# A change to a kernel

A Trainium2 kernel in raw Bass. Each change is traced through the code before it is run; then its result is given, and at the end why.

## The inputs

From the reference program:

~~~python
kernel_name = 'mk_decoder_postln_d1_seqx_r8_95b9ea'
~~~

The reference program's inputs, by name, type and shape:

~~~text
x: float32 [16, 56, 256]
ctx_2048: float32 [16, 1500, 256]
mask_BxS2_ik0: int32 [16, 1500]
L0_attn_Wq: float32 [256, 256]
L0_attn_bq: float32 [256]
L0_attn_Wk: float32 [256, 128]
L0_attn_bk: float32 [128]
L0_attn_Wv: float32 [256, 128]
L0_attn_bv: float32 [128]
L0_attn_Wo: float32 [256, 256]
L0_attn_bo: float32 [256]
L0_attn_Wr: float32 [256, 16]
L0_attn_br: float32 [16]
L0_xattn_Wq: float32 [256, 256]
L0_xattn_bq: float32 [256]
L0_xattn_Wk: float32 [256, 256]
L0_xattn_bk: float32 [256]
L0_xattn_Wv: float32 [256, 256]
L0_xattn_bv: float32 [256]
L0_xattn_Wo: float32 [256, 256]
L0_xattn_bo: float32 [256]
L0_xattn_ln_gamma: float32 [256]
L0_xattn_ln_beta: float32 [256]
L0_xattn_residual_scale: float32 []
L0_ffn_weight_up: float32 [1024, 256]
L0_ffn_weight_down: float32 [256, 1024]
L0_ffn_norm_weight: float32 [256]
L0_ffn_gamma: float32 [256]
~~~

## The kernel

This version passes the check below. Parts that the changes do not touch are left out, as marked.

~~~python
from contextlib import ExitStack
import numpy as np
import concourse.bass as bass
from concourse import mybir
F32 = mybir.dt.float32
F32R = mybir.dt.float32r
BF16 = mybir.dt.bfloat16
I32 = mybir.dt.int32
ALU = mybir.AluOpType
ACT = mybir.ActivationFunctionType
AX = mybir.AxisListType
B, SEQ, D = 16, 56, 256
CTX = 1500
NH, HD = 16, 16
NKV = 8
HID = 1024
TOPK = SEQ // 2
TILES = B // 2
G3 = 4
GROUPS = TILES // G3
SLOT = 64
KD = D // 128
CT = 125
NT = CTX // CT
NCH = 3
CH = CTX // NCH
TPC = NT // NCH
QUAD = 4 * SEQ
# ... lines 29 to 34 left out
MAGIC = 1.5 * 2.0 ** 23
QB = 127.0
R_BQK, R_BO1, R_BO2, R_LNG, R_LNB, R_NW, R_FG = 0, 384, 640, 896, 1152, 1408, 1664
R_ALL = 1920
C_BV1, C_BQ2, C_BK2, C_BV2, C_BR, C_RS = 0, 2, 6, 8, 10, 11
# ... lines 40 to 45 stand in the diff
    shape = list(ap.shape)
    shape[axis] = n
    return ap.to_broadcast(shape)
def build(nc, x, xT, ctxT, mask, w_qk, w_v, w_r, w_o, w_q2, w_k2, w_v2, w_o2, w_up, w_down,
          rows, cols, consts, out):
    with ExitStack() as ctx:
        def sb(name, shape, dt=F32):
            return ctx.enter_context(nc.sbuf_tensor(name, shape, dt))
        def sem(name):
            return ctx.enter_context(nc.semaphore(name))
        SC = ctx.enter_context(nc.psum_tensor("SC", [128, 2, 2, 512], F32))
        ACC = ctx.enter_context(nc.psum_tensor("ACC", [128, 2, 512], F32))
        W0 = ctx.enter_context(nc.psum_tensor("W0", [128, 512], F32))
        W1 = ctx.enter_context(nc.psum_tensor("W1", [128, 512], F32))
        W = [W0, W1]
        Wb = [w[:, :].bitcast(BF16) for w in W]
        kc = sb("kc", [128, K_ALL])
# ... lines 63 to 67 left out
        rc = sb("rc", [128, R_ALL])
        cc = sb("cc", [128, C_ALL])
        ident_b = sb("ident_b", [128, 128], BF16)
        ones = sb("ones", [128, 64])
        ones_b = sb("ones_b", [128, 64], BF16)
        half = sb("half", [128, G3])
        mark = sb("mark", [1, 2])
        pbuf = sb("pbuf", [128, 4 * 2 * HQ])
        wqk, wv, wr, wo, wq2 = (
            pbuf[:, KD * o:KD * (o + n)].rearrange("p (k n) -> p k n", k=KD)
            for o, n in ((0, 384), (384, 128), (512, 32), (544, D), (800, 512)))
        wo2 = sb("wo2", [128, KD, D])
        wk_hi = sb("wk_hi", [128, KD, D], F32R)
        wk_lo = sb("wk_lo", [128, KD, D], F32R)
        wv_hi = sb("wv_hi", [128, KD, D], F32R)
        wv_lo = sb("wv_lo", [128, KD, D], F32R)
        wup = sb("wup", [128, KD, HID], BF16)
        wdn = sb("wdn", [128, HID // 128, D], F32R)
        wsum = sb("wsum", [128, 2])
        wscale = sb("wscale", [128, 2])
# ... lines 88 to 90 left out
        rs = sb("rs", [128, 1])
        mscale = sb("mscale", [CT, B * NT])
        mbias = sb("mbias", [CT, B * NT])
        x1_all = sb("x1_all", [128, TILES, D])
        q2_all = sb("q2_all", [128, TILES, 4, 128])
        oT_all = q2_all[:, :, 0:KD, :].rearrange("p t j n -> p j t n")
# ... lines 97 to 109 left out
        pT = sb("pT", [128, NKV, 128])
        vbd = sb("vbd", [128, 2, NKV, 32])
        raw = [v2[i][:, :, :].rearrange("p a n -> p (a n)") for i in range(2)]
        at = [0]
        def cut(n):
            i, o = at[0] // (NT * D), at[0] % (NT * D)
            if o + n > NT * D:
                i, o = i + 1, 0
            at[0] = i * NT * D + o + n
            return raw[i][:, o:o + n]
        early_at = [0]
        def cut_early(n):
            early_at[0] += n
            assert early_at[0] <= 8 * CTX
            return early[:, early_at[0] - n:early_at[0]]
# ... lines 125 to 151 left out
        T1[0].kbd, T1[0].pT, T1[0].vbd = kbd, pT, vbd
        T1[1].kbd = cut_early(2 * NKV * SEQ).rearrange("p (b n) -> p b n", b=2)
        T1[1].pT = cut_early(NKV * 128).rearrange("p (g n) -> p g n", g=NKV)
        T1[1].vbd = cut_early(2 * NKV * 32).rearrange("p (b g n) -> p b g n", b=2, g=NKV)
        er = cut(64)
        sg = [cut(SEQ + 4) for _ in range(3)]
        m8 = cut(8)
        negm = sb("negm", [128, SEQ], BF16)
        drop = cut_early(NH * SEQ // 2).bitcast(BF16).rearrange("p (h k) -> p h k", h=NH)
# ... lines 161 to 175 stand in the diff
        wk_raw, wv_raw = (raw[0][:, 2 * HID + 512 * i:2 * HID + 512 * i + 512] for i in range(2))
        mski = kbd[0:CT, 0, 0:B * NT].bitcast(I32)
        accm, denm = kbd[:, 0, :], kbd[:, 1, :]
        acc_own, den_own, rec_own = (
            pT[:, :, :].rearrange("p g n -> p (g n)")[:, 128 * i:128 * i + 2 * SEQ] for i in range(3))
# ... lines 181 to 248 left out
        v_ready = sem("v_ready")
# ... lines 250 to 260 left out
        den_read = sem("den_read")
        den_folded = sem("den_folded")
        rec_ready = sem("rec_ready")
        o2_ready = sem("o2_ready")
# ... lines 265 to 271 stand in the diff
        xqT_ready = sem("xqT_ready")
        xqT_copied = sem("xqT_copied")
        up_ready = sem("up_ready")
        z_ready = sem("z_ready")
# ... lines 276 to 279 left out
        dn_ready = sem("dn_ready")
        dn_read = sem("dn_read")
# ... lines 282 to 284 left out
        def _(sp):
            sp.dma_start(kc[:, :], consts).then_inc(const_in, 16)
            sp.dma_start(cc[:, :], cols).then_inc(const_in, 16)
            sp.dma_start(rc[:, :], rows.partition_broadcast(128)).then_inc(const_in, 16)
# ... lines 289 to 293 left out
            sp.dma_start(wo2[:, :, :], w_o2.rearrange("(k p) n -> p k n", p=128)).then_inc(wself_in, 16)
# ... lines 295 to 341 left out
        def _(te):
# ... lines 343 to 347 left out
            def stage1(r, u, phase):
# ... lines 349 to 394 left out
                elif phase == 4:
                    te.wait_ge(pTa_copied, t + 1)
                    te.wait_ge(pTb_copied, t + 1)
                    for g in range(NKV):
                        for b in range(2):
                            c = 128 * (g // 4) + SLOT * b
                            mm = te.matmul(m.W[0][32 * (g % 4):32 * (g % 4) + 32, c:c + SLOT], m.vbd[:, b, g, :],
                                           m.pT[:, g, SLOT * b:SLOT * b + SLOT], start=True, stop=True)
                    mm.then_inc(oT_ready, 1)
                elif phase == 5:
                    te.wait_ge(oT_copied, t * 2 + 2)
                    for k in range(KD):
                        mm = te.matmul(m.W[1][:, 0:D], m.oT[:, k, :], wo[:, k, :], start=k == 0, stop=k == KD - 1)
                    mm.then_inc(o1_ready, 1)
                elif phase == 6:
                    te.wait_ge(x1_ready, t * 2 + 2)
                    for j in range(KD):
                        mm = te.transpose(m.W[0][:, 128 * j:128 * j + 128], m.y1[:, 128 * j:128 * j + 128], ident)
                    mm.then_inc(x1T_ready, 1)
                elif phase == 7:
                    te.wait_ge(x1T_copied, t + 1)
                    for q in range(4):
                        for k in range(KD):
                            mm = te.matmul(m.W[1][:, 128 * q:128 * q + 128], wq2[:, k, 128 * q:128 * q + 128],
                                           m.x1T[:, k, :], start=k == 0, stop=k == KD - 1)
                    mm.then_inc(q2_ready, 1)
# ... lines 421 to 424 left out
            def pair(r, more):
# ... lines 426 to 435 left out
                stage1(0, u, 0)
            with te.Fori(0, TILES // 2 - 1) as r:
                pair(r, True)
# ... lines 439 to 445 stand in the diff
                    te.wait_ge(chi_ready, m * NCH + (c + 1))
                    te.wait_ge(clo_ready, m * NCH + (c + 1))
                if r < 2:
                    if not first:
                        te.wait_ge(v_ready, m * NT + (TPC * c + r - 1))
                    n = 0
                    for wi, ci in three:
                        w = (wk_hi, wk_lo)[wi]
                        for kk in range(KD):
                            mm = te.matmul(W[r][:, 0:CH], w[:, kk, 128 * r:128 * r + 128],
                                           cparts[ci][:, c, kk, :], start=n == 0, stop=n == 5)
                            n += 1
                    mm.then_inc(w_ready[r], 1)
                else:
                    for bank in range(2):
                        i = 2 * (r - 2) + bank
                        if r == 2:
                            te.wait_ge(k_ready, m * (2 * NCH) + (2 * c + bank + 1))
                        else:
# ... lines 465 to 470 stand in the diff
                            for kk in range(KD):
                                mm = te.matmul(W[bank][0:CT, 0:D], cparts[ci][:, c, kk, CT * i:CT * i + CT],
                                               w[:, kk, :], start=n == 0, stop=n == 5)
                                n += 1
                        mm.then_inc(w_ready[bank], 1)
            def scores(n, par, i, prev):
# ... lines 477 to 482 left out
                for q in range(4):
                    for part in range(2):
                        mm = te.matmul(SC[0:CT, i % 2, q // 2, QUAD * (q % 2):QUAD * (q % 2) + QUAD],
                                       kst[par][:, q, CT * i:CT * i + CT], qbd[par][part][:, q, :, :],
                                       start=part == 0, stop=part == 1)
                mm.then_inc(s2_ready, 1)
            def weigh(n, par, i, prev=False):
                te.wait_ge(p2_clip, n * NT + (i + 1))
                te.wait_ge(v_ready, n * NT + (i + 1))
                if i == 0 and prev:
                    te.wait_ge(acc_read, n)
                for q in range(4):
                    mm = te.matmul(ACC[64 * (q % 2):64 * (q % 2) + 64, q // 2, 0:QUAD],
                                   v2[par][0:CT, i, 64 * q:64 * q + 64],
                                   p2[i % 3][:, QUAD * q:QUAD * q + QUAD],
                                   start=i == 0, stop=i == NT - 1)
                mm.then_inc(pv_done, 1)
            def denominators(n, project):
                te.wait_ge(p2_added, n * (NT - 1) + (NT - 1))
                if project:
                    te.wait_ge(v_ready, n * NT + (2 * NT + 1))
                for q in range(4):
# ... lines 505 to 540 stand in the diff
                    te.wait_ge(h_ready, g * G3 + (i - 1))
                for j in range(2):
                    for k in range(KD):
                        mm = te.matmul(SC[:, i % 2, j, :], xqT[:, i, k, :], wup[:, k, 512 * j:512 * j + 512],
                                       start=k == 0, stop=k == KD - 1)
                mm.then_inc(up_ready, 1)
            def turn(g, i):
                te.wait_ge(h_ready, g * G3 + (i + 1))
                for hh in range(2):
                    if i >= 1:
                        te.wait_ge(hTlo_ready, g * (2 * G3) + (2 * i + hh - 1))
                    for k in range(4):
                        mm = te.transpose(ACC[:, hh, 128 * k:128 * k + 128],
                                          th[i][:, 512 * hh + 128 * k:512 * hh + 128 * k + 128], ident)
                    mm.then_inc(hT_ready, 1)
            def down(g, i):
                if i >= 2:
                    te.wait_ge(dn_read, g * G3 + (i - 1))
                for part, ready in ((0, hThi_ready), (1, hTlo_ready)):
                    for hh in range(2):
                        te.wait_ge(ready, g * (2 * G3) + (2 * i + hh + 1))
                        for k in range(4 * hh, 4 * hh + 4):
                            mm = te.matmul(W[i % 2][:, 0:D], hT[i % 2][part][:, k, :],
# ... lines 564 to 576 stand in the diff
                        for k in range(KD):
                            o = 128 * (KD * (i % 2) + k)
                            mm = te.transpose(Wb[pair][:, o:o + 128], xq[:, i, 128 * k:128 * k + 128], ident_b[:, :])
                    mm.then_inc(xqT_ready, 1)
# ... lines 581 to 588 left out
        def _(se):
            def stage1(r, u, phase):
                t, m = r * 2 + u, T1[u]
                if phase == 0:
                    se.wait_ge(rv_ready, t + 1)
# ... lines 594 to 596 left out
                elif phase == 1:
                    se.wait_ge(qT_ready, t + 1)
                    se.copy(m.qT.rearrange("p j n -> p (j n)"), m.W[0][:, 0:256]).then_inc(qT_copied, 1)
                elif phase == 2:
                    se.wait_ge(s1_sub, t * 2 + 2)
                    se.activation(m.pe3, m.pe3, ACT.Exp, scale=SCALE).then_inc(p1_exp, 1)
# ... lines 603 to 605 left out
                elif phase == 4:
                    se.wait_ge(oT_ready, t + 1)
                    for j in range(2):
                        se.activation(m.oT[:, j, :], m.W[0][:, 128 * j:128 * j + 128], ACT.Identity,
                                      bias=cc[:, C_BV1 + j:C_BV1 + j + 1]).then_inc(oT_copied, 1)
# ... lines 611 to 613 left out
                elif phase == 6:
                    se.wait_ge(q2_ready, t + 1)
                    for q in range(4):
                        se.activation(q2_all[:, bass.ds(t, 1), q, :].rearrange("p o n -> p (o n)"),
                                      m.W[1][:, 128 * q:128 * q + 128], ACT.Identity,
                                      bias=cc[:, C_BQ2 + q:C_BQ2 + q + 1]).then_inc(q2_copied, 1)
            se.wait_ge(set_cols, 2)
            def pair(r, more):
# ... lines 622 to 635 left out
            def evacuate(m, par, k, item0, item1):
                c, r = k // TPC, k % TPC
                if r < 2:
                    bank, item = ((0, item0 + (3 * c + 1)), (1, item1 + (3 * c + 1)))[r]
                    se.wait_ge(w_ready[bank], item)
                    for h in range(2):
                        se.activation(kst[par][64 * h:64 * h + 64, 2 * r + h, CH * c:CH * c + CH],
                                      W[bank][64 * h:64 * h + 64, 0:CH], ACT.Identity,
                                      bias=cc[64 * h:64 * h + 64, C_BK2 + r:C_BK2 + r + 1])\
                          .then_inc(khi_ready, 1)
                else:
                    for bank, item in ((0, item0), (1, item1)):
# ... lines 648 to 654 stand in the diff
                    se.wait_ge(p2_added, n * (NT - 1) + max(i - 3, 1))
                elif prev:
                    se.wait_ge(pv_done, n * NT + (i - 2))
                    se.wait_ge(p2_added, n * (NT - 1) + (i - 2))
                col = n * NT + i
                se.activation(p2[i % 3].rearrange("p (a n) -> p a n", a=2),
                              SC[0:CT, i % 2, :, 0:HQ], ACT.Exp,
                              bias=mbias[:, bass.ds(col, 1)], scale=mscale[:, bass.ds(col, 1)])\
# ... lines 663 to 671 stand in the diff
            for k in range(NT):
# ... lines 673 to 690 stand in the diff
                            Wb[pair][:, 0:512]).then_inc(xqT_copied, 1)
                for i in range(G3 + 1):
# ... lines 693 to 699 stand in the diff
                        for hh in range(2):
                            se.wait_ge(hT_ready, g * (2 * G3) + (2 * (i - 1) + hh + 1))
                            se.copy(hT[(i - 1) % 2][0][:, 4 * hh:4 * hh + 4, :].rearrange("p k n -> p (k n)"),
                                    ACC[:, hh, :]).then_inc(hThi_ready, 1)
        @block.gpsimd
        def _(ge):
            ge.memset(ones[:, :], 1.0).then_inc(set_ones, 1)
            ge.memset(ones_b[:, :], 1.0).then_inc(set_ones, 1)
            ge.memset(half[:, :], -0.5).then_inc(set_ones, 1)
            ge.wait_ge(set_ones, 3)
            def dropped(r):
                ge.wait_ge(negm_ready, r + 1)
                ge.tensor_tensor(drop, spread(negm[:, :], 1, NH), spread(dh, 2, SEQ), ALU.mult)\
                  .then_inc(drop_ready, 1)
            def root(r):
                for u in range(2):
                    ge.wait_ge(y1_veps, r * 2 + (u + 1))
                    ge.tensor_tensor(T1[u].rstd, T1[u].veps, half[:, 0:1], ALU.pow).then_inc(y1_rstd, 1)
            dropped(0)
            with ge.Fori(0, TILES // 2 - 1) as r:
                root(r)
                dropped(r + 1)
            root(TILES // 2 - 1)
            def split_low(m, par, c):
# ... lines 724 to 731 stand in the diff
                        split_low(n + 2, par, 0)
                    if i == 8 and prep1:
                        split_low(n + 2, par, 1)
                    if i >= 1:
                        ge.wait_ge(p2_clip, n * NT + (i + 1))
                        if i == 1:
                            ge.wait_ge(den_ready, n + 1)
                        if i >= 2:
                            ge.wait_ge(p2_added, n * (NT - 1) + (i - 1))
                        first = p2[0] if i == 1 else psum2
                        ge.tensor_tensor(psum2, first, p2[i % 3], ALU.add)\
                          .then_inc(p2_added, 1)
            for c in range(NCH):
# ... lines 745 to 759 stand in the diff
            ve.tensor_copy(ident_b[:, :], ident)
            ve.memset(mark[:, :], 0.0)
            ve.tensor_scalar(nbr[:, :], cc[:, C_BR:C_BR + 1], -1.0, None, ALU.mult).then_inc(set_cols, 1)
            ve.tensor_scalar(rs[:, :], cc[:, C_RS:C_RS + 1], 0.0, 0.3, ALU.max, ALU.min).then_inc(set_cols, 1)
            ve.tensor_scalar(mbias[:, :], mski, 0.5, None, ALU.is_gt).then_inc(set_mask, 1)
            ve.wait_ge(set_mask, 1)
            ve.tensor_scalar(mscale[:, :], mbias[:, :], SCALE, None, ALU.mult)
            ve.tensor_scalar(mbias[:, :], mbias[:, :], CLIP, -CLIP, ALU.mult, ALU.add).then_inc(set_mask, 1)
            for hi, lo, r, arrived in ((wk_hi, wk_lo, wk_raw, wk_in), (wv_hi, wv_lo, wv_raw, wv_in)):
# ... lines 769 to 771 left out
                ve.wait_ge(wkv_split, 1 if r is None else (1 if hi is wk_hi else 3))
                ve.tensor_tensor(lo[:, :, :], r, hi[:, :, :].bitcast(F32), ALU.subtract).then_inc(wkv_split, 1)
# ... lines 774 to 778 left out
            ve.tensor_scalar(wscale[:, :], W0[:, 0:2], 1.0 / (D * HID), 1e-8, ALU.mult, ALU.max)\
              .then_inc(wq_mean, 1)
            ve.wait_ge(wq_mean, 1)
            ve.reciprocal(winv[:, :], wscale[:, :]).then_inc(wq_inv, 1)
            ve.tensor_scalar(sgam[:, :], rc[:, R_FG:R_FG + D], wscale[:, 1:2], None, ALU.mult)
            ve.wait_ge(wq_inv, 1)
            for i, (r, o) in enumerate(((up_raw, wup), (down_raw, wdn))):
                ve.tensor_scalar(r, r, winv[:, i:i + 1], MAGIC, ALU.mult, ALU.add).then_inc(wq_scaled, 1)
                ve.wait_ge(wq_scaled, i + 1)
                ve.tensor_scalar(r, r, -MAGIC, 1.0, ALU.add, ALU.min).then_inc(wq_round, 1)
                ve.wait_ge(wq_round, i + 1)
                ve.tensor_scalar(o[:, :, :].rearrange("p k n -> p (k n)"), r, -1.0, None, ALU.max)\
                  .then_inc(wq_done, 1)
            def wait_apart(semaphore, value):
                ve.wait_ge(semaphore, value)
                ve.tensor_copy(mark[:, 1:2], mark[:, 0:1])
            def stage1(r, u, phase):
                t, m = r * 2 + u, T1[u]
                if phase == 0:
                    ve.wait_ge(qk_ready, t + 1)
                    ve.tensor_tensor(m.qk, m.P[0][:, 0:384], rc[:, R_BQK:R_BQK + 384], ALU.add).then_inc(qk_biased, 1)
                    ve.wait_ge(qk_biased, t + 1)
# ... lines 801 to 803 left out
                    ve.tensor_tensor(c3, q3, spread(cos, 1, 24), ALU.mult).then_inc(rope_cos, 1)
# ... lines 805 to 811 left out
                    ve.tensor_tensor(m.qkr, m.qkr, m.rcos, ALU.add).then_inc(roped, 1)
                elif phase == 1:
                    ve.wait_ge(er_ready, t + 1)
                    for b in range(2):
                        ve.tensor_tensor(
# ... lines 817 to 819 left out
                            spread(spread(dj, 2, HD), 1, NKV), ALU.mult).then_inc(vbd_ready, 1)
                elif phase == 2:
                    ve.wait_ge(x_in[u], r * 16 + 16)
                    ve.tensor_tensor(m.xb, m.xt, rc[:, R_BO1:R_BO1 + D], ALU.add).then_inc(xb_ready, 1)
# ... lines 824 to 939 left out
            def finish(n, t, b, part):
# ... lines 941 to 943 left out
                elif part == 1:
# ... lines 945 to 947 left out
                    only_own(denm, W0[:, 0:HQ].rearrange(h4, a=2, h=4)).then_inc(den_read, 1)
                    wait_apart(den_read, n + 1)
                    fold(den_own, denm).then_inc(den_folded, 1)
                elif part == 2:
                    ve.wait_ge(den_folded, n + 1)
                    ve.reciprocal(rec_own, den_own).then_inc(rec_ready, 1)
                else:
                    ve.wait_ge(acc_folded, n + 1)
                    ve.wait_ge(rec_ready, n + 1)
                    ve.tensor_tensor(oT_all[:, :, bass.ds(t, 1), SLOT * b:SLOT * b + SEQ].rearrange(
                                         "p a o q -> p (a o) q"),
# ... lines 959 to 965 stand in the diff
                if i == 0 and next0:
                    split_high(n + 1, 1 - b, 2)
                if i == 4 and next1:
                    split_high(n + 2, b, 0)
                if i == 8 and next1:
                    split_high(n + 2, b, 1)
                if next0:
                    if 5 <= i < 9:
                        queries(n + 1, t if b == 0 else t + 1, 1 - b, 1 - b, i - 5)
                    keys_low(n + 1, 1 - b, i)
# ... lines 976 to 987 stand in the diff
                queries(0, 0, 0, 0, s)
            for k in range(NT):
                keys_low(0, 0, k)
            for c in range(2):
                ve.wait_ge(v_ready, TPC * (c + 1))
# ... lines 993 to 1068 stand in the diff
                        ve.scalar_tensor_tensor(th[i].rearrange("p (a n) -> p a n", a=2),
                                                th[i].rearrange("p (a n) -> p a n", a=2), 1.0,
                                                SC[:, i % 2, :, :], ALU.add, ALU.mult).then_inc(h_ready, 1)
                    if 1 <= i <= G3:
                        hi, lo = hT[(i - 1) % 2]
                        if i >= 3:
                            ve.wait_ge(dn_ready, g * G3 + (i - 2))
                        for hh in range(2):
                            ks = slice(4 * hh, 4 * hh + 4)
                            ve.wait_ge(hThi_ready, g * (2 * G3) + (2 * (i - 1) + hh + 1))
                            ve.tensor_tensor(lo[:, ks, :].rearrange("p k n -> p (k n)"), ACC[:, hh, :],
                                             hi[:, ks, :].bitcast(F32).rearrange("p k n -> p (k n)"),
# ... lines 1081 to 1102 stand in the diff
    import concourse.bacc as bacc
    from concourse.bass_utils import run_bass_kernel_spmd
    a = {k: np.asarray(v) for k, v in inputs.items()}
    def padded(rows):
        o = np.zeros((B, SLOT, rows.shape[-1]), np.float32)
        o[:, :SEQ] = rows
        return o.reshape(TILES, 2 * SLOT, rows.shape[-1])
    order = np.concatenate([np.arange(HD) + HD * h for j in range(2) for h in range(j, NH, 2)])
    x = padded(a["x"])
    quads = np.concatenate([np.arange(64 * q, 64 * q + 64) for q in range(4) for _ in range(2)])
# ... lines 1113 to 1169 left out
~~~

## The check

Each version is built for the chip and then run in the instruction-level simulator with its race detector on. The run must end, and the outputs must be finite and agree with the reference within bounds. A version can fail by a data race, a semaphore race, a deadlock, NaN or inf, wrong values, a read of memory that it has not written, or a refusal by the build. The simulator fills memory that was never written with NaN and refuses most reads of bytes that still belong to an earlier tile.

## Change 1, to the kernel above

~~~diff
--- before.py
+++ after.py
@@ -40,6 +40,9 @@
 C_ALL = 12
 K_ID, K_D8, K_D4, K_DJ, K_DH, K_COS, K_SIN = 0, 128, 136, 140, 142, 158, 174
 K_ALL = 190
+FRONT_AT = 6
+FRONT_OPS = 21
+POWER_OPS = (3, 9, 12)
 LAG = 4
 def spread(ap, axis, n):
     ap = ap.unsqueeze(axis)
@@ -161,15 +164,24 @@
         at[0] = 0
         early_at[0] = 0
         wide = G3 * D
-        oTb = cut_early(KD * G3 * 128).rearrange("p (j n) -> p j n", j=KD)
-        xb3, dl, x2, xn = (cut_early(wide).rearrange("p (i n) -> p i n", i=G3) for _ in range(4))
+        xb3, x2 = (cut_early(wide).rearrange("p (i n) -> p i n", i=G3) for _ in range(2))
         xq = cut_early(wide // 2).bitcast(BF16).rearrange("p (i n) -> p i n", i=G3)
         xqT = cut_early(wide // 2).bitcast(BF16).rearrange("p (i j n) -> p i j n", i=G3, j=KD)
         th = [cut_early(HID) for _ in range(G3)]
         stats3 = cut(6 * G3).rearrange("p (i n) -> p i n", i=G3)
         mv3 = cut(2 * G3).rearrange("p (i n) -> p i n", i=G3)
-        ssq3, eps3, rstd3, amax3, rmax3, s5 = (cut(G3) for _ in range(6))
-        bo2rs = cut(D)
+        eps3, rstd3 = (cut(G3) for _ in range(2))
+        xq_all = sb("xq_all", [128, TILES, D], BF16)
+        s5_all = sb("s5_all", [128, TILES])
+        oTb = sb("oTb", [128, KD, 128])
+        f_small = sb("f_small", [128, 13])
+        f_stats, f_mv = f_small[:, 0:6], f_small[:, 6:8]
+        f_eps, f_rstd, f_ssq, f_amax, f_rmax = (f_small[:, 8 + i:9 + i] for i in range(5))
+        pT_flat = pT[:, :, :].rearrange("p g n -> p (g n)")
+        vbd_flat = vbd[:, :, :, :].rearrange("p b g n -> p (b g n)")
+        f_dl, f_xb = pT_flat[:, 3 * 128:3 * 128 + D], pT_flat[:, 3 * 128 + D:3 * 128 + 2 * D]
+        f_x2, f_xn = vbd_flat[:, 0:D], vbd_flat[:, D:2 * D]
+        bo2rs = sb("bo2rs", [128, D])
         hT = [[c[:, :, :, :].rearrange("p c k n -> p (c k n)")[:, HID * i:HID * i + HID].rearrange(
             "p (k n) -> p k n", k=8) for c in (chi, clo)] for i in range(2)]
         up_raw, down_raw = (raw[i][:, 0:2 * HID] for i in range(2))
@@ -265,7 +277,11 @@
         bo2_scaled = sem("bo2_scaled")
         o3_biased = sem("o3_biased")
         d3_ready = sem("d3_ready")
-        d3_steps = sem("d3_steps")
+        d3_read = sem("d3_read")
+        f3_steps = sem("f3_steps")
+        x2_ready = sem("x2_ready")
+        x2_stats = sem("x2_stats")
+        x2_aggr = sem("x2_aggr")
         v3_ready = sem("v3_ready")
         pow_done = sem("pow_done")
         xq_ready = sem("xq_ready")
@@ -439,7 +455,7 @@
             pair(TILES // 2 - 1, False)
             three = ((0, 0), (0, 1), (1, 0))
             cparts = (chi, clo)
-            def kv_piece(m, k, prev=False):
+            def kv_piece(m, k, prev=False, front=None):
                 c, r = k // TPC, k % TPC
                 first = isinstance(m, int) and m == 0 and c == 0
                 if r == 0:
@@ -465,6 +481,8 @@
                             te.wait_ge(v_ready, m * NT + (TPC * c + bank + 1))
                         if r == 3 and c == 0 and bank == 0 and prev:
                             te.wait_ge(den_read, m - 1)
+                        if k == 7 and bank == 0 and front is not None:
+                            te.wait_ge(d3_read, front + 1)
                         n = 0
                         for wi, ci in three:
                             w = (wv_hi, wv_lo)[wi]
@@ -505,36 +523,46 @@
                     mm = te.matmul(W0[64 * (q % 2):64 * (q % 2) + 64, QUAD * (q // 2):QUAD * (q // 2) + QUAD],
                                    ones[0:CT, :], psum2[:, QUAD * q:QUAD * q + QUAD], start=True, stop=True)
                 mm.then_inc(den_ready, 1)
-            def step(n, par, i, project, prev):
+            def out_project(tile):
+                te.wait_ge(o3_biased, tile * 2 + 2)
+                for k in range(KD):
+                    mm = te.matmul(W0[:, 0:D], oTb[:, k, :], wo2[:, k, :], start=k == 0, stop=k == KD - 1)
+                mm.then_inc(d3_ready, 1)
+            def step(n, par, i, project, prev, front=None):
                 scores(n, par, i, prev)
                 if project:
-                    kv_piece(n + 1, i, prev)
+                    kv_piece(n + 1, i, prev, front)
                 if i >= 2:
                     weigh(n, par, i - 2, prev)
                 elif prev:
                     weigh(n - 1, 1 - par, NT - 2 + i)
                 if i == 2 and prev:
                     denominators(n - 1, project)
-            def batch(n, par, project, project_next):
+                if i == 6 and front is not None:
+                    te.wait_ge(v_ready, n * NT + (NT + 5))
+                    out_project(front)
+            def batch(n, par, project, project_next, front=None):
                 for i in range(LAG, NT):
-                    step(n, par, i, project, True)
+                    step(n, par, i, project, True, front)
                 for i in range(LAG):
                     step(n + 1, 1 - par, i, project_next, True)
             for k in range(NT):
                 kv_piece(0, k)
             for i in range(LAG):
                 step(0, 0, i, True, False)
-            with te.Fori(0, TILES - 1) as t:
-                batch(t * 2, 0, True, True)
+            batch(0, 0, True, True)
+            batch(1, 1, True, True)
+            with te.Fori(1, TILES - 1) as t:
+                batch(t * 2, 0, True, True, front=t - 1)
                 batch(t * 2 + 1, 1, True, True)
-            batch(B - 2, 0, True, False)
+            batch(B - 2, 0, True, False, front=TILES - 2)
             for i in range(LAG, NT):
                 step(B - 1, 1, i, False, True)
             weigh(B - 1, 1, NT - 2)
             weigh(B - 1, 1, NT - 1)
             denominators(B - 1, False)
-            te.wait_ge(o2_ready, B)
             te.wait_ge(wq_done, 2)
+            out_project(TILES - 1)
             def up(g, i):
                 te.wait_ge(xqT_copied, g * 2 + (i // 2 + 1))
                 if i >= 2:
@@ -564,13 +592,6 @@
                                            wdn[:, k, :], start=part == 0 and k == 0, stop=part == 1 and k == 7)
                 mm.then_inc(dn_ready, 1)
             with te.Fori(0, GROUPS) as g:
-                te.wait_ge(o3_biased, g * 2 + 2)
-                for i in range(G3):
-                    for k in range(KD):
-                        mm = te.matmul(SC[:, 0, i // 2, D * (i % 2):D * (i % 2) + D],
-                                       oTb[:, k, 128 * i:128 * i + 128], wo2[:, k, :],
-                                       start=k == 0, stop=k == KD - 1)
-                mm.then_inc(d3_ready, 1)
                 for pair in range(2):
                     te.wait_ge(xq_ready, g * 2 + (pair + 1))
                     for i in (2 * pair, 2 * pair + 1):
@@ -648,7 +669,12 @@
                         se.wait_ge(w_ready[bank], item + (3 * c + r))
                         se.copy(v2[par][0:CT, TPC * c + 2 * (r - 2) + bank, :], W[bank][0:CT, 0:D])\
                           .then_inc(v_ready, 1)
-            def step(n, par, i, project, prev):
+            def bias_sums(tile):
+                se.wait_ge(o2_ready, tile * 2 + 2)
+                for j in range(KD):
+                    se.activation(oTb[:, j, :], oT_all[:, j, bass.ds(tile, 1), :].rearrange("p o n -> p (o n)"),
+                                  ACT.Identity, bias=cc[:, C_BV2 + j:C_BV2 + j + 1]).then_inc(o3_biased, 1)
+            def step(n, par, i, project, prev, front=None):
                 se.wait_ge(s2_ready, n * NT + (i + 1))
                 if i >= 3:
                     se.wait_ge(pv_done, n * NT + (i - 2))
@@ -663,9 +689,11 @@
                   .then_inc(p2_exp, 1)
                 if project:
                     evacuate(n + 1, 1 - par, i, n * 9 + 9, n * 9 + 9)
-            def batch(n, par, project, project_next):
+                if i == 4 and front is not None:
+                    bias_sums(front)
+            def batch(n, par, project, project_next, front=None):
                 for i in range(LAG, NT):
-                    step(n, par, i, project, True)
+                    step(n, par, i, project, True, front)
                 for i in range(LAG):
                     step(n + 1, 1 - par, i, project_next, True)
             se.wait_ge(set_mask, 2)
@@ -673,18 +701,16 @@
                 evacuate(0, 0, k, 0, 0)
             for i in range(LAG):
                 step(0, 0, i, True, False)
-            with se.Fori(0, TILES - 1) as t:
-                batch(t * 2, 0, True, True)
+            batch(0, 0, True, True)
+            batch(1, 1, True, True)
+            with se.Fori(1, TILES - 1) as t:
+                batch(t * 2, 0, True, True, front=t - 1)
                 batch(t * 2 + 1, 1, True, True)
-            batch(B - 2, 0, True, False)
+            batch(B - 2, 0, True, False, front=TILES - 2)
             for i in range(LAG, NT):
                 step(B - 1, 1, i, False, True)
-            se.wait_ge(o2_ready, B)
+            bias_sums(TILES - 1)
             with se.Fori(0, GROUPS) as g:
-                for j in range(KD):
-                    se.activation(oTb[:, j, :].rearrange("p (t n) -> p t n", t=G3),
-                                  oT_all[:, j, bass.ds(g * G3, G3), :], ACT.Identity,
-                                  bias=cc[:, C_BV2 + j:C_BV2 + j + 1]).then_inc(o3_biased, 1)
                 for pair in range(2):
                     se.wait_ge(xqT_ready, g * 2 + (pair + 1))
                     se.copy(xqT[:, 2 * pair:2 * pair + 2, :, :].rearrange("p i j n -> p (i j n)"),
@@ -693,7 +719,7 @@
                     if i < G3:
                         se.wait_ge(up_ready, g * G3 + (i + 1))
                         se.activation(th[i].rearrange("p (a n) -> p a n", a=2), SC[:, i % 2, :, :], ACT.Tanh,
-                                      scale=s5[:, i:i + 1]).then_inc(z_ready, 1)
+                                      scale=s5_all[:, bass.ds(g * G3 + i, 1)]).then_inc(z_ready, 1)
                     if i >= 1:
                         if i >= 3:
                             se.wait_ge(dn_ready, g * G3 + (i - 2))
@@ -724,8 +750,15 @@
                 ge.wait_ge(chi_ready, m * NCH + (c + 1))
                 ge.tensor_tensor(clo[:, c, :, :], craw[:, (par * NCH + c) % 2, :, :], chi[:, c, :, :].bitcast(F32), ALU.subtract)\
                   .then_inc(clo_ready, 1)
-            def attend(n, par, prep0=True, prep1=True):
+            def front_power(tile, s):
+                ge.wait_ge(v3_ready, tile * 3 + (s + 1))
+                ge.tensor_tensor(f_rstd, f_eps, half[:, 0:1], ALU.pow).then_inc(pow_done, 1)
+            def attend(n, par, prep0=True, prep1=True, front=None):
                 for i in range(NT):
+                    if front is not None:
+                        for s, at_op in enumerate(POWER_OPS):
+                            if at_op == i - FRONT_AT + NT * par:
+                                front_power(front, s)
                     if i == 0 and prep0:
                         split_low(n + 1, 1 - par, 2)
                     if i == 4 and prep1:
@@ -745,15 +778,18 @@
                 split_low(0, 0, c)
             split_low(1, 1, 0)
             split_low(1, 1, 1)
-            with ge.Fori(0, TILES - 1) as t:
-                attend(t * 2, 0)
-                attend(t * 2 + 1, 1)
-            attend(B - 2, 0, prep1=False)
-            attend(B - 1, 1, prep0=False, prep1=False)
+            attend(0, 0)
+            attend(1, 1)
+            with ge.Fori(1, TILES - 1) as t:
+                attend(t * 2, 0, front=t - 1)
+                attend(t * 2 + 1, 1, front=t - 1)
+            attend(B - 2, 0, prep1=False, front=TILES - 2)
+            attend(B - 1, 1, prep0=False, prep1=False, front=TILES - 2)
+            for s in range(3):
+                front_power(TILES - 1, s)
             with ge.Fori(0, GROUPS) as g:
-                for s in range(4):
-                    ge.wait_ge(v3_ready, g * 4 + (s + 1))
-                    ge.tensor_tensor(rstd3, eps3, half[:, :], ALU.pow).then_inc(pow_done, 1)
+                ge.wait_ge(v3_ready, g + (3 * TILES + 1))
+                ge.tensor_tensor(rstd3, eps3, half[:, :], ALU.pow).then_inc(pow_done, 1)
         @block.vector
         def _(ve):
             ve.wait_ge(const_in, 64)
@@ -959,7 +995,69 @@
                                      acc_own.rearrange("p (a q) -> p a q", a=2),
                                      rec_own.rearrange("p (a q) -> p a q", a=2), ALU.mult)\
                       .then_inc(o2_ready, 1)
-            def step(n, t, b, i, next0, next1, prev=None):
+            counted = [op not in (0, *POWER_OPS) for op in range(FRONT_OPS)]
+            per_tile = sum(counted)
+            def front(op, tile):
+                row = {name: rc[:, name:name + D] for name in (R_LNG, R_LNB, R_NW)}
+                mean, var = f_mv[:, 0:1], f_mv[:, 1:2]
+                x1 = x1_all[:, bass.ds(tile, 1), :].rearrange("p o n -> p (o n)")
+                before = tile * per_tile + sum(counted[:op])
+                if op == 0:
+                    ve.wait_ge(d3_ready, tile + 1)
+                elif op == 1:
+                    ve.wait_ge(d3_read, tile + 1)
+                elif op in (2, 8, 11, 18, 19, 20):
+                    wait_apart(f3_steps, before)
+                else:
+                    ve.wait_ge(f3_steps, before)
+                if op in (6, 10, 13):
+                    ve.wait_ge(pow_done, tile * 3 + ((6, 10, 13).index(op) + 1))
+                if op == 0:
+                    ins = ve.scalar_tensor_tensor(f_dl, W0[:, 0:D], rs[:, :], bo2rs[:, :], ALU.mult, ALU.add)
+                elif op == 1:
+                    ins = ve.bn_stats(f_stats, f_dl)
+                elif op == 2:
+                    ins = ve.bn_aggr(f_mv, f_stats)
+                elif op == 3:
+                    ins = ve.tensor_scalar(f_eps, var, 1e-5, None, ALU.add)
+                elif op == 4:
+                    ins = ve.scalar_tensor_tensor(f_dl, f_dl, mean, row[R_LNG], ALU.subtract, ALU.mult)
+                elif op == 5:
+                    ins = ve.tensor_tensor(f_xb, x1, row[R_LNB], ALU.add)
+                elif op == 6:
+                    ins = ve.scalar_tensor_tensor(f_x2, f_dl, f_rstd, f_xb, ALU.mult, ALU.add)
+                elif op == 7:
+                    ins = ve.bn_stats(f_stats, f_x2)
+                elif op == 8:
+                    ins = ve.bn_aggr(f_mv, f_stats)
+                elif op == 9:
+                    ins = ve.tensor_scalar(f_eps, var, 1e-5, None, ALU.add)
+                elif op == 10:
+                    ins = ve.tensor_scalar(f_x2, f_x2, mean, f_rstd, ALU.subtract, ALU.mult)
+                elif op == 11:
+                    ins = ve.tensor_tensor_reduce(f_xn, f_x2, f_x2, 1.0, 0.0, ALU.mult, ALU.add, f_ssq)
+                elif op == 12:
+                    ins = ve.tensor_scalar(f_eps, f_ssq, 1.0 / D, 1e-6, ALU.mult, ALU.add)
+                elif op == 13:
+                    ins = ve.scalar_tensor_tensor(f_xn, f_x2, f_rstd, row[R_NW], ALU.mult, ALU.mult)
+                elif op == 14:
+                    ins = ve.tensor_reduce(f_amax, f_xn, AX.X, ALU.max, apply_absolute_value=True)
+                elif op == 15:
+                    ins = ve.tensor_scalar(f_amax, f_amax, 1e-8, None, ALU.max)
+                elif op == 16:
+                    ins = ve.reciprocal(f_rmax, f_amax)
+                elif op == 17:
+                    ins = ve.tensor_scalar(f_xn, f_xn, QB, f_rmax, ALU.mult, ALU.mult)
+                elif op == 18:
+                    ins = ve.tensor_scalar(xq_all[:, bass.ds(tile, 1), :].rearrange("p o n -> p (o n)"), f_xn,
+                                           MAGIC, -MAGIC, ALU.add, ALU.add)
+                elif op == 19:
+                    ins = ve.tensor_scalar(s5_all[:, bass.ds(tile, 1)], f_amax, 0.5 / QB, wscale[:, 0:1],
+                                           ALU.mult, ALU.mult)
+                else:
+                    ins = ve.tensor_copy(x1, f_x2)
+                ins.then_inc(d3_read if op == 0 else v3_ready if op in POWER_OPS else f3_steps, 1)
+            def step(n, t, b, i, next0, next1, prev=None, op=None, tile=None):
                 ve.wait_ge(p2_exp, n * NT + (i + 1))
                 ve.tensor_scalar(p2[i % 3], p2[i % 3], EXP_MAX, EXP_MIN, ALU.min, ALU.max)\
                   .then_inc(p2_clip, 1)
@@ -976,12 +1074,16 @@
                 if prev is not None:
                     for part in {1: (0,), 2: (1,), 3: (2, 3)}.get(i, ()):
                         finish(n - 1, *prev, part)
-            def batch(n, t, b, next0, next1, next2):
+                if tile is not None and 0 <= op < FRONT_OPS:
+                    front(op, tile)
+            def batch(n, t, b, next0, next1, next2, tile=None):
                 t1, b1 = (t, 1) if b == 0 else (t + 1, 0)
                 for i in range(LAG, NT):
-                    step(n, t, b, i, next0, next1)
+                    step(n, t, b, i, next0, next1, None, NT * b + i - FRONT_AT, tile)
                 for i in range(LAG):
-                    step(n + 1, t1, b1, i, next1, next2, prev=(t, b))
+                    step(n + 1, t1, b1, i, next1, next2, (t, b), NT * (b + 1) + i - FRONT_AT, tile)
+            ve.tensor_scalar(bo2rs[:, :], rc[:, R_BO2:R_BO2 + D], rs[:, :], None, ALU.mult).then_inc(bo2_scaled, 1)
+            ve.wait_ge(bo2_scaled, 1)
             for c in range(NCH):
                 split_high(0, 0, c)
             for s in range(4):
@@ -993,76 +1095,26 @@
                 split_high(1, 1, c)
             for i in range(LAG):
                 step(0, 0, 0, i, True, True)
-            with ve.Fori(0, TILES - 1) as t:
-                batch(t * 2, t, 0, True, True, True)
-                batch(t * 2 + 1, t, 1, True, True, True)
-            batch(B - 2, TILES - 1, 0, True, False, False)
+            batch(0, 0, 0, True, True, True)
+            batch(1, 0, 1, True, True, True)
+            with ve.Fori(1, TILES - 1) as t:
+                batch(t * 2, t, 0, True, True, True, t - 1)
+                batch(t * 2 + 1, t, 1, True, True, True, t - 1)
+            batch(B - 2, TILES - 1, 0, True, False, False, TILES - 2)
             for i in range(LAG, NT):
-                step(B - 1, TILES - 1, 1, i, False, False)
+                step(B - 1, TILES - 1, 1, i, False, False, None, NT + i - FRONT_AT, TILES - 2)
+            for op in range(2 * NT - FRONT_AT, FRONT_OPS):
+                front(op, TILES - 2)
             for part in range(4):
                 finish(B - 1, TILES - 1, 1, part)
-            K3 = 20
-            ve.tensor_scalar(bo2rs, rc[:, R_BO2:R_BO2 + D], rs[:, :], None, ALU.mult).then_inc(bo2_scaled, 1)
-            ve.wait_ge(bo2_scaled, 1)
+            for op in range(FRONT_OPS):
+                front(op, TILES - 1)
             def stage3(g):
-                done = [0]
-                tiles = range(G3)
-                def then(ins, apart=False):
-                    done[0] += 1
-                    ins.then_inc(d3_steps, 1)
-                    (wait_apart if apart else ve.wait_ge)(d3_steps, g * K3 + done[0])
-                def moments(v, s, with_stats=True):
-                    if with_stats:
-                        for i in tiles:
-                            last = ve.bn_stats(stats3[:, i, :], v[:, i, :])
-                        then(last, apart=True)
-                    for i in tiles:
-                        last = ve.bn_aggr(mv3[:, i, :], stats3[:, i, :])
-                    then(last)
-                    ve.tensor_scalar(eps3, mv3[:, :, 1], 1e-5, None, ALU.add).then_inc(v3_ready, 1)
-                def row(name):
-                    return rc[:, name:name + D]
-                ve.tensor_tensor(xb3, x1_all[:, bass.ds(g * G3, G3), :], spread(row(R_LNB), 1, G3), ALU.add)
-                ve.wait_ge(d3_ready, g + 1)
-                then(ve.scalar_tensor_tensor(
-                    dl, SC[:, 0, :, :].rearrange("p a (i n) -> p (a i) n", i=2), rs[:, :],
-                    spread(bo2rs, 1, G3), ALU.mult, ALU.add), apart=True)
-                moments(dl, 0)
-                for i in tiles:
-                    last = ve.scalar_tensor_tensor(dl[:, i, :], dl[:, i, :], mv3[:, i, 0:1], row(R_LNG),
-                                                   ALU.subtract, ALU.mult)
-                then(last)
-                ve.wait_ge(pow_done, g * 4 + 1)
-                for i in tiles:
-                    last = ve.scalar_tensor_tensor(x2[:, i, :], dl[:, i, :], rstd3[:, i:i + 1], xb3[:, i, :],
-                                                   ALU.mult, ALU.add)
-                then(last, apart=True)
-                moments(x2, 1)
-                ve.wait_ge(pow_done, g * 4 + 2)
-                for i in tiles:
-                    last = ve.tensor_scalar(x2[:, i, :], x2[:, i, :], mv3[:, i, 0:1], rstd3[:, i:i + 1],
-                                            ALU.subtract, ALU.mult)
-                then(last, apart=True)
-                for i in tiles:
-                    last = ve.tensor_tensor_reduce(xn[:, i, :], x2[:, i, :], x2[:, i, :], 1.0, 0.0,
-                                                   ALU.mult, ALU.add, ssq3[:, i:i + 1])
-                then(last)
-                ve.tensor_scalar(eps3, ssq3, 1.0 / D, 1e-6, ALU.mult, ALU.add).then_inc(v3_ready, 1)
-                ve.wait_ge(pow_done, g * 4 + 3)
-                for i in tiles:
-                    last = ve.scalar_tensor_tensor(xn[:, i, :], x2[:, i, :], rstd3[:, i:i + 1], row(R_NW),
-                                                   ALU.mult, ALU.mult)
-                then(last, apart=True)
-                then(ve.tensor_reduce(amax3, xn, AX.X, ALU.max, apply_absolute_value=True))
-                then(ve.tensor_scalar(amax3, amax3, 1e-8, None, ALU.max))
-                then(ve.reciprocal(rmax3, amax3))
-                for i in tiles:
-                    last = ve.tensor_scalar(xn[:, i, :], xn[:, i, :], QB, rmax3[:, i:i + 1], ALU.mult, ALU.mult)
-                then(last)
-                ve.tensor_scalar(s5, amax3, 0.5 / QB, wscale[:, 0:1], ALU.mult, ALU.mult)
+                last_row = TILES * per_tile
                 for pair in range(2):
-                    ve.tensor_scalar(xq[:, 2 * pair:2 * pair + 2, :], xn[:, 2 * pair:2 * pair + 2, :],
-                                     MAGIC, -MAGIC, ALU.add, ALU.add).then_inc(xq_ready, 1)
+                    wait_apart(f3_steps, last_row)
+                    ve.tensor_copy(xq[:, 2 * pair:2 * pair + 2, :],
+                                   xq_all[:, bass.ds(g * G3 + 2 * pair, 2), :]).then_inc(xq_ready, 1)
                 for i in range(G3 + 2):
                     if i < G3:
                         ve.wait_ge(z_ready, g * G3 + (i + 1))
@@ -1081,22 +1133,27 @@
                                              ALU.subtract).then_inc(hTlo_ready, 1)
                     if i >= 2:
                         j = i - 2
-                        ve.wait_ge(dn_ready, g * G3 + (j + 1))
-                        ve.scalar_tensor_tensor(xb3[:, j, :], W[j % 2][:, 0:D], s5[:, j:j + 1],
+                        wait_apart(dn_ready, g * G3 + (j + 1))
+                        ve.scalar_tensor_tensor(xb3[:, j, :], W[j % 2][:, 0:D], s5_all[:, bass.ds(g * G3 + j, 1)],
                                                 sgam[:, :], ALU.mult, ALU.mult).then_inc(dn_read, 1)
-                        ve.wait_ge(dn_read, g * G3 + (j + 1))
-                        then(ve.scalar_tensor_tensor(x2[:, j, :], x2[:, j, :], 2.0, xb3[:, j, :],
-                                                     ALU.mult, ALU.add), apart=True)
-                        last = ve.bn_stats(stats3[:, j, :], x2[:, j, :])
-                then(last, apart=True)
-                moments(x2, 3, with_stats=False)
-                wait_apart(pow_done, g * 4 + 4)
-                for i in tiles:
+                        wait_apart(dn_read, g * G3 + (j + 1))
+                        ve.scalar_tensor_tensor(
+                            x2[:, j, :], x1_all[:, bass.ds(g * G3 + j, 1), :].rearrange("p o n -> p (o n)"),
+                            2.0, xb3[:, j, :], ALU.mult, ALU.add).then_inc(x2_ready, 1)
+                        wait_apart(x2_ready, g * G3 + (j + 1))
+                        ve.bn_stats(stats3[:, j, :], x2[:, j, :]).then_inc(x2_stats, 1)
+                wait_apart(x2_stats, g * G3 + G3)
+                for i in range(G3):
+                    last = ve.bn_aggr(mv3[:, i, :], stats3[:, i, :])
+                last.then_inc(x2_aggr, 1)
+                ve.wait_ge(x2_aggr, g + 1)
+                ve.tensor_scalar(eps3, mv3[:, :, 1], 1e-5, None, ALU.add).then_inc(v3_ready, 1)
+                wait_apart(pow_done, g + (3 * TILES + 1))
+                for i in range(G3):
                     last = ve.tensor_scalar(x1_all[:, bass.ds(g * G3 + i, 1), :].rearrange("p o n -> p (o n)"),
                                             x2[:, i, :], mv3[:, i, 0:1], rstd3[:, i:i + 1],
                                             ALU.subtract, ALU.mult)
                 last.then_inc(y3_ready, 1)
-                assert done[0] == K3, done[0]
             with ve.Fori(0, GROUPS) as g:
                 stage3(g)
 def kernel(**inputs):
~~~

### Trace

1. Hunks in diff order.
   - Constants: FRONT_AT=6, 21 ops, powers at ops 3, 9, 12.
   - Buffers: `xq_all`, `s5_all`, `oTb`, `f_small` and `bo2rs` get their own SBUF; `f_dl`/`f_xb` lie in `pT`, `f_x2`/`f_xn` in `vbd`.
   - Semaphores: `d3_steps` goes; `d3_read`, `f3_steps`, `x2_ready`, `x2_stats`, `x2_aggr` come.
   - TensorE: `kv_piece` gains a `d3_read` wait; `out_project` writes W0; batches 0 and 1 are peeled; the SC projection leaves the group loop.
   - ScalarE: `bias_sums` per tile; Tanh scale from `s5_all`.
   - GpSimd: `front_power`, then one power per group.
   - VectorE: `front(op, tile)` per step; `bo2rs` earlier; `stage3` shortened.

2. Aliases and space. `pT` has 8*128=1024 columns. `acc_own`, `den_own` and `rec_own` end at 112, 240 and 368; `f_dl` is 384:640 and `f_xb` 640:896. `vbd_flat` has 512 columns, filled by `f_x2` and `f_xn`. No overlap with `finish`. Stage 1's matmuls on these buffers precede attention in TensorE order, and VectorE has since waited on TensorE's later results. Other aliases would be in left-out lines. New SBUF is 4096+32+1024+52+1024=6228 bytes per partition. The total cannot be formed, since several allocations are left out; the visible ones suggest it is high but do not show it over.

3. Does `out_project` overwrite W0 before ScalarE has read it? At i=6, `kv_piece(n+1, 6)` has c=1, r=2, so it fills W0 then W1. Each batch gives 12 `v_ready` increments, four per c. The copy of W0 at k=6 is number 12(n+1)+5. The wait is `te.wait_ge(v_ready, n * NT + (NT + 5))`, the same number: for n=2, 41. The next W0 writer is k=7 bank 0, which waits `d3_read, front + 1`. VectorE's op 0, the sole reader, increments `d3_read`. So TensorE, ScalarE and VectorE never share the bank at once, as the Trainium skill's PSUM page requires. W0's denominators come at i=2 and are read in `finish` part 1, before `o2_ready`. `project` is true at i=6 for n=2,4,...,14, so the awaited copies exist.

4. Operands of `out_project`. `bias_sums(t-1)` runs at i=4 of batch 2t and waits `o2_ready` 2t. `finish(2t-1)` part 3 gives that at i=3 of batch 2t. It waits before TensorE's `o3_biased` 2t, the two activations per tile. Can the next tile overwrite `oTb` under a matmul? VectorE waits `d3_ready` for the former tile before it can issue the next `o2_ready`, which ScalarE awaits. That chain closes it. Columns of `oT_all` past 56 keep q2 values, which are finite.

5. Schedule of the front ops. VectorE with b=0, i=4..11 gets ops -2..5; i=0..3 of the odd batch gets 6..9; b=1, i=4..11 gets 10..17; the tail i=0..3 gets 18..21, and 21 is skipped. All 21 run once. For tile 6, ops -2..5, 6..9, 10..17 run and `range(18, 21)` finishes; tile 7 runs all after `finish`.

6. Can GpSimd and VectorE block each other? GpSimd awaits op 3 before its work at i=9 of the even batch, op 9 at odd i=3, op 12 at odd i=6. VectorE emits op 3 after clipping step 9. Its step needs `p2_exp` 10, and ScalarE's step 9 needs `p2_added` 6 of that batch, already issued by GpSimd's i≤8. VectorE's op 6 awaits the first power at odd i=0. GpSimd gets there without later VectorE work. At odd i=3 VectorE's `finish(n-1)` needs the former batch's sums, which GpSimd has completed; odd i=6 resembles i=9. Op 0 at i=6 awaits TensorE, which awaits ScalarE's k=6 copy; that copy does not need a later VectorE step. TensorE's `weigh(n, par, 4)` needs clip 5, past. No cycle.

7. Same-engine hazards in `front`. The Trainium skill says the DRAIN that follows every Vector op does not make a same-engine read-after-write safe, so each must have a wait or an explicit drain. There are 21-4=17 counted ops. Op 1 waits `d3_read`; op 2 waits count 1; op 3 and op 4 wait count 2; op 5 waits 3; op 6 waits 4 and the power. `f_eps` is rewritten at op 9 after op 6 awaited the power that read it. `f_mv` is rewritten at op 8: op 3's read completed before that power too. Second power overwrites `f_rstd`: op 9 waited for op 8, hence op 6's read is done. Op 13 awaits the third; op 12 had waited op 11, hence op 10. Ops 14–17 chain through `f_amax`, `f_rmax`, `f_xn`. Op 20 reads `f_x2` after its last counted writer. Next tile's op 0 writes `f_dl` long after op 6 was awaited. Final count is 136 and stage 3 waits 136.

8. Semaphore counts. Three `v3_ready` and `pow_done` per tile total 24; groups wait `g + (3 * TILES + 1)`, 25 and 26. `d3_ready`, `d3_read` reach 8 and `o3_biased` 16. Each has one incrementing engine, and each in-loop multiplier uses t-1 starting at 0.

9. Removed projection in the group loop. Does `up(g,0)` write SC while it is still read? For g=0, `xqT_copied` follows ScalarE's last softmax reads. For g=1, VectorE's final SC use and W reads precede its next `xq_ready`, then transposes, then `xqT_copied`. The last VectorE work of g=0 waits `x2_ready`, `x2_stats`, `x2_aggr` and `pow_done` in turn, so W0/W1 are released. `xq` is rewritten after that group's transposes, known through `z_ready`.

10. Stage 3 values and first writes. `xq_all` and `s5_all` are written by ops 18 and 19 for all 8 tiles before `xq_ready`. ScalarE's Tanh reads `s5_all` behind `up_ready`, so the chain reaches it. `x1_all` holds normalized `f_x2` after op 20; `2*x1+xb3` equals the former `2*x2+xb3`. Group writes of y touch four tiles; the other group reads its own four. `mv3` and `eps3` are guarded by `x2_aggr` and the power. Formula for op 19 matches the removed one, and BF16 holds integers to 127 exactly.

11. Operands and peeled calls. Op 0 reads one PSUM tensor, its bias from SBUF; GpSimd touches SBUF only. Integer n in `batch(0...)` feeds `bass.ds` as the B-2 call did. `bo2rs` has its wait before use; `rs` was computed at setup.

12. Finding: no unordered access or missing increment was reached. The riskiest new access is `out_project` into W0 amid key/value production; the `v_ready` 12n+17 wait and the `d3_read` wait at k=7 close it. What remains is SBUF space and aliases in left-out lines. The forecast is that the version passes.

Verdict before the run: it passes the check (chance of passing: 83 in 100).

### Result

The version failed with a data race.

~~~text
RaceCondition: Single-core race (core 0)
WRITE(mark) without proper synchronization with prior op WRITE(mark) which is DVE instruction #458, but this WRITE is only synchronized with DVE instructions through #457.
Prior Instruction I-5156 : DVE TensorCopy wait:S[den_read]>=R[DVE_tmp_5011] out=[dt.float32@mark_set+1:[[2, 1], [1, 1]]] in=[dt.float32@mark_set:[[2, 1], [1, 1]]] 
Current Instruction I-5161 : DVE TensorCopy wait:S[f3_steps]>=R[DVE_tmp_5158] out=[dt.float32@mark_set+1:[[2, 1], [1, 1]]] in=[dt.float32@mark_set:[[2, 1], [1, 1]]] 
~~~

## Why change 1 failed

Another version passed the same check. Against the failing version:

~~~diff
--- before.py
+++ after.py
@@ -74,7 +74,7 @@
         ones = sb("ones", [128, 64])
         ones_b = sb("ones_b", [128, 64], BF16)
         half = sb("half", [128, G3])
-        mark = sb("mark", [1, 2])
+        mark = sb("mark", [1, 256])
         pbuf = sb("pbuf", [128, 4 * 2 * HQ])
         wqk, wv, wr, wo, wq2 = (
             pbuf[:, KD * o:KD * (o + n)].rearrange("p (k n) -> p k n", k=KD)
@@ -825,9 +825,11 @@
                 ve.wait_ge(wq_round, i + 1)
                 ve.tensor_scalar(o[:, :, :].rearrange("p k n -> p (k n)"), r, -1.0, None, ALU.max)\
                   .then_inc(wq_done, 1)
+            marks = [0]
             def wait_apart(semaphore, value):
+                marks[0] += 1
                 ve.wait_ge(semaphore, value)
-                ve.tensor_copy(mark[:, 1:2], mark[:, 0:1])
+                ve.tensor_copy(mark[:, marks[0]:marks[0] + 1], mark[:, 0:1])
             def stage1(r, u, phase):
                 t, m = r * 2 + u, T1[u]
                 if phase == 0:
~~~

The message names two VectorE copies, both from `wait_apart`, whose last line `ve.tensor_copy(mark[:, 1:2], mark[:, 0:1])` always writes the same column and increments nothing.

In step i=2 after an even batch, `finish` part 1 runs `wait_apart(den_read, n + 1)`. The `only_own` instruction raising `den_read` is likely #457, and the mark copy #458 (I-5156). `fold` follows. `front` then runs op 12 + 2 - 6 = 8, hence `wait_apart(f3_steps, before)`. That count was met by op 7, issued one step earlier, so the second copy (I-5161) is ordered only through #457. The wait that would cover #458, `ve.wait_ge(den_folded, n + 1)`, comes at i=3. Op 20 at i=2 after an odd batch meets part 1 likewise.

Deciding rule, from the message: a VectorE write needs a wait or an explicit drain covering an earlier VectorE write to the same bytes. In the passing kernel the `den_folded` wait stood before the next printed `wait_apart`.

The repair's `marks[0] += 1` and wider `mark` give each call that Python makes while building the kernel its own column. That removes the shared bytes and adds no wait. Both copies store the 0.0 from `ve.memset(mark[:, :], 0.0)`, and only column 0 is read, so by the code a chip's results would be unharmed: only the checker objects.

The trace in hindsight. Step 7 went wrong. It listed same-engine hazards in `front` for the `f_` buffers only and treated `wait_apart(f3_steps, before)` as a pure wait, although the printed helper also writes `mark`. Step 5 had the schedule that places op 8 and op 20 at i=2, and step 2 looked at `finish` only for overlaps in `pT`. Setting `{1: (0,), 2: (1,), 3: (2, 3)}` beside op 8 would have shown two mark writes with no covering wait between them. Step 12's "no unordered access" is therefore false.

Steps 9 and 10 passed over a second case. In `stage3`, `wait_apart(f3_steps, last_row)` runs twice with the same count of 136, so the second wait does not cover the first mark copy. By the rule in the message this is likely also a race; not run. The repaired version gives the two Python-unrolled calls different columns. In the `i` loop of `stage3`, no printed wait covers the mark copy behind `x2_ready` before the next `wait_apart(dn_ready, ...)` copy either; that is likely a third case, also not run.

To carry over. When a change interleaves calls of a helper that writes a fixed scratch location, list that write as an access and check that a wait before each next call covers the previous call's write, not merely the data being awaited.
